# A change to a kernel

A Trainium2 kernel in raw Bass for eight cores. Each change is traced through the code before it is run; then its result is given, and at the end why.

## The inputs

From the reference program:

~~~python
kernel_name = 'mk_recurrent_d1_jaxref_1024_a8fac0'
~~~

The reference program's inputs, by name, type and shape, before any split over the cores:

~~~text
L0_attn_hidden_states: float32 [16, 2048, 1024]
L0_attn_x0_mu: float32 [1024]
L0_attn_x0_w: float32 [160, 1024]
L0_attn_x2_w: float32 [1024, 160]
L0_attn_x_bias: float32 [5, 1024]
L0_attn_r_w: float32 [512, 1024]
L0_attn_w_w1: float32 [64, 1024]
L0_attn_w_w2: float32 [512, 64]
L0_attn_w_b2: float32 [512]
L0_attn_k_w: float32 [512, 1024]
L0_attn_v_w: float32 [1024, 1024]
L0_attn_g_w: float32 [1024, 1024]
L0_attn_bonus: float32 [4, 128]
L0_attn_gn_w: float32 [1024]
L0_attn_gn_b: float32 [1024]
L0_attn_o_w: float32 [1024, 1024]
L0_ffn_w_gate: int32 [3072, 1024]
L0_ffn_w_up: int32 [3072, 1024]
L0_ffn_w_down: int32 [1024, 3072]
~~~

## The kernel

This version passes the check below. Parts that the changes do not touch are left out, as marked.

~~~python
import numpy as np
import concourse.bass as bass
import concourse.mybir as mybir
from concourse.bass_utils import run_bass_kernel_spmd
F32 = mybir.dt.float32
BF16 = mybir.dt.bfloat16
I32 = mybir.dt.int32
U8 = mybir.dt.uint8
AF = mybir.ActivationFunctionType
ALU = mybir.AluOpType
AX = mybir.AxisListType
B, L, D = 16, 2048, 1024
NCORES = 8
SPC = B // NCORES
T = 512
NMT = L // T
NST = T // 128
TH = T // 2
NC = D // 128
KD, VD, NH, DK, DV, CH = 512, 1024, 4, 128, 256, 32
GLR, LR, HHID = 64, 32, 3072
NHC = HHID // 128
EPS = 1e-5
INV127 = 1.0 / 127.0
NCH = T // CH
W33 = NCH * 33
def host_consts():
    t = np.arange(128)
    sel = np.tile((t[:, None] < t[None, :]).astype(np.uint8), (1, NH))
    ident = np.zeros((128, 64), np.int32)
    ident[t, t // 2] = np.where(t % 2, 0x3F800000, 0x3F80)
    return {"c_ident": ident, "c_sel": sel}
IR, IW, IK, IV, IG = 0, 1, 2, 3, 4
X0_ORDER = [IR, IK, IV, IG, IW]
def host_weights(inp):
    d = {}
    def lhsT_tiles(w):
        o, i = w.shape
        return np.ascontiguousarray(w.T.reshape(i // 128, 128, o).transpose(1, 0, 2))
    def halves(w):
        return np.stack([lhsT_tiles(w[0:512]), lhsT_tiles(w[512:1024])])
# ... lines 42 to 67 left out
    wd = np.asarray(inp["L0_ffn_w_down"])
    gu = np.stack([wg.reshape(NHC, 128, NC, 128).transpose(0, 3, 2, 1),
                   wu.reshape(NHC, 128, NC, 128).transpose(0, 3, 2, 1)], axis=2)
    d["w_gu"] = np.ascontiguousarray(gu)
    d["w_fd"] = np.ascontiguousarray(
        wd.T.reshape(NHC, 128, 2, 512).transpose(2, 1, 0, 3))
    return d
WSHAPES = {
# ... lines 76 to 80 left out
    "w_w2": ([65, KD], F32), "w_u": ([128, NH], F32),
    "w_gn": ([1, 4, 512], F32),
    "w_x0mu": ([128, NC], F32),
    "w_gu": ([NHC, 128, 2, NC, 128], I32), "w_fd": ([2, 128, NHC, 512], I32),
    "c_ident": ([128, 64], I32), "c_sel": ([128, NH * 128], U8),
}
N_MT = SPC * NMT
LAST = N_MT - 1
NGU = 6
RING = ["r", "k", "v0", "v1", "g0", "g1", "o0", "o1"]
LAST_CAST_GU = [3 if h < 4 else 2 + (h + h // 4) % 4 for h in range(NHC)]
LAST_CAST_RING = [3, 3, 3, 3, 4, 4, 1, 1]
LAST_CAST_WD = [[0, 0, 0, 0], [0, 0, 0, 0]]
LAST_CAST = 5
MIX_POS = {IW: 0, IR: 1, IK: 2, IV: 3, IG: 4}
XIN_SLOT = {IW: 0, IR: 1, IK: 0, IV: 1, IG: 0}
def tally(uses):
    casts = plain = kept = 0
    for i, last in uses:
        if i <= last:
            casts += 1
            kept += i == last
        else:
            plain += 1
    return casts, plain, kept
def gu_counts(it, hc):
    return tally([(i, LAST_CAST_GU[h]) for i in range(it + 1)
                  for h in range(hc % NGU, NHC, NGU) if (i, h) <= (it, hc)])
def ring_counts(it, j):
    return tally([(i, LAST_CAST_RING[h]) for i in range(it + 1)
                  for h in range(j % 4, 8, 4) if (i, h) <= (it, j)])
def wd_counts(it, half, g):
    return tally([(i, LAST_CAST_WD[h][g]) for i in range(it + 1)
                  for h in range(2) if (i, h) <= (it, half)])
def build_program():
    nc = bass.Bass("TRN2", target_bir_lowering=False,
                   dynamic_dma_scratch_size=8192)
    x_d = nc.dram_tensor("x", [SPC, L, D], F32, kind="ExternalInput").ap()
    out_d = nc.dram_tensor("out", [SPC, L, D], F32, kind="ExternalOutput").ap()
    wdr = {n: nc.dram_tensor(n, shp, dt, kind="ExternalInput").ap()
           for n, (shp, dt) in WSHAPES.items()}
    kept_gu = nc.dram_tensor("kept_gu", [NHC, 128, 2, NC, 128], BF16).ap()
    kept_ring = nc.dram_tensor("kept_ring", [8, 128, NC, 512], BF16).ap()
    kept_wd = nc.dram_tensor("kept_wd", [2, 4, 128, 6, 512], BF16).ap()
    ring_src = [wdr["w_r"], wdr["w_k"], wdr["w_v"][0], wdr["w_v"][1],
                wdr["w_g"][0], wdr["w_g"][1], wdr["w_o"][0], wdr["w_o"][1]]
    A = nc.alloc_sbuf_tensor
    sb_ring = A("sb_ring", [128, 4, NC, 512], BF16)
# ... lines 129 to 131 left out
    sb_wx2 = A("sb_wx2", [128, 5, 2, 128], BF16)
    sb_ww2 = A("sb_ww2", [65, KD], BF16)
    sb_u = A("sb_u", [128, NH], BF16)
    sb_gnw = A("sb_gnw", [128, D], BF16)
    sb_gnb = A("sb_gnb", [128, D], BF16)
    sb_x0mu = A("sb_x0mu", [128, NC], F32)
    sb_xb = A("sb_xb", [128, 5, NC], F32)
    sb_id = A("sb_id", [128, 128], BF16)
    sb_sel = A("sb_sel", [128, NH * 128], U8)
    sb_smask = A("sb_smask", [128, W33], BF16)
    sb_wd = A("sb_wd", [128, NHC, 512], BF16)
    sb_gu = A("sb_gu", [128, NGU, 2, NC, 128], BF16)
    sb_hall = A("sb_hall", [128, NHC, T], BF16)
    sb_xnT = A("sb_xnT", [128, NC, T], BF16)
    sb_dT = A("sb_dT", [128, NC, T], BF16)
    sb_xin = A("sb_xin", [128, 2, NC, T], BF16)
    sb_v = A("sb_v", [128, NST, VD], BF16)
    sb_gate = A("sb_gate", [128, NST, VD], BF16)
    sb_q = A("sb_q", [128, NH, T], BF16)
    sb_k = A("sb_k", [128, NH, T], BF16)
# ... lines 152 to 157 left out
    sb_wc = A("sb_wc", [128, NH, NCH, 33], F32)
    sb_x5 = A("sb_x5", [128, 2, T], BF16)
    sb_h1 = A("sb_h1", [65, T], BF16)
    sb_scr = A("sb_scr", [128, 2, 512], BF16)
# ... lines 162 to 173 left out
    sb_bs = A("sb_bs", [128, NH, 6], F32)
    sb_mv = A("sb_mv", [128, NH, 2], F32)
    sb_ve = A("sb_ve", [128, NH], F32)
    sb_rs = A("sb_rs", [128, NH], F32)
    sb_mh = A("sb_mh", [128, NH], F32)
    dT_f = sb_dT[:].rearrange("p c t -> p (c t)")
    o_sb = dT_f[:, 0:2048].bitcast(F32)
    z_sb = dT_f[:, 2048:3072]
    xnt = [dT_f[:, 3072:4096], sb_x5[:].rearrange("p s t -> p (s t)")]
    x_ln = [sb_xin[:, 1].rearrange("p c t -> p (c t)")[:, 2048 * j:2048 * (j + 1)
                                                      ].bitcast(F32)
            for j in range(2)]
    res = [sb_xin[:, 0].rearrange("p c t -> p (c t)")[:, 2048 * j:2048 * (j + 1)
                                                     ].bitcast(F32)
           for j in range(2)]
    x_first = x_ln + res
    res = res + [b[:].rearrange("p h t -> p (h t)").bitcast(F32)
                 for b in (sb_ke, sb_k)]
    sg_sb = sb_x64[:].rearrange("p h t -> p (h t)").bitcast(F32)
# ... lines 193 to 198 left out
    x5_v = sb_ksT[:].rearrange("p h t -> p (h t)")
    x5_rep = {IR: x5_r, IK: x5_k, IV: x5_v, IG: x5_r}
    x5_src = {IR: sb_x5[0:32, 0, :], IK: sb_x5[32:64, 0, :],
              IV: sb_x5[64:96, 0, :], IG: sb_x5[96:128, 0, :]}
    gn_ones = sb_hall[0:1, 19, 0:128]
    gn_rows = sb_hall[0:1, 20:24, :]
    dd4 = sb_dd[:].rearrange("p h (b c) -> p (h b) c", c=4)
    PB = [nc.alloc_psum_tensor("PB%d" % i, [128, 512], F32) for i in range(8)]
    GB = [PB[0], PB[2]]
    UB = [PB[1], PB[3]]
    PM = PB[4:8]
# ... lines 210 to 216 left out
    def S(name):
        if name not in sems:
            sems[name] = nc.alloc_semaphore(name)
        return sems[name]
    (d_id, d_cst, d_x0w, d_x2w, d_w2c, d_gn) = (
        S("d_" + n) for n in ("id", "cst", "x0w", "x2w", "w2c", "gn"))
    d_x = [S("d_x0"), S("d_x1")]
    d_res = [S("d_res%d" % t) for t in range(NST)]
    d_out = [S("d_out%d" % t) for t in range(NST)]
    d_gu = [S("d_gu%d" % i) for i in range(NGU)]
    d_ring = [S("d_ring%d" % i) for i in range(4)]
    d_wd = [S("d_wd%d" % i) for i in range(4)]
    l_gu = [S("l_gu%d" % i) for i in range(NGU)]
    l_ring = [S("l_ring%d" % i) for i in range(4)]
    l_wd = [S("l_wd%d" % i) for i in range(4)]
    k_gu = [S("k_gu%d" % i) for i in range(NGU)]
    k_ring = [S("k_ring%d" % i) for i in range(4)]
    k_wd = [S("k_wd%d" % i) for i in range(4)]
    (a_stat, a_x5, a_silu, a_h1, a_q, a_k, a_we, a_exE, a_exI, a_exS, a_dd,
     a_v, a_g, a_D, a_ksT, a_ogT) = (S("a_" + n) for n in (
         "stat", "x5", "silu", "h1", "q", "k", "we", "exE", "exI", "exS", "dd",
         "v", "g", "D", "ksT", "ogT"))
    (v_init, v_xnt, v_xnT, v_xin0, v_mx, v_xin, v_h, v_qk, v_dg, v_scan, v_suf,
     v_fac, v_S, v_o, v_sel, v_bn, v_og, v_sg, v_out) = (
         S("v_" + n) for n in (
             "init", "xnt", "xnT", "xin0", "mx", "xin", "h", "qk", "dg", "scan",
             "suf", "fac", "S", "o", "sel", "bn", "og", "sg", "out"))
    (t_xn, t_gu, t_x0, t_mx, t_w1, t_r, t_k, t_w2, t_dg, t_v, t_g, t_mt, t_ks,
     t_ow, t_wd, t_D, t_og, t_O) = (S("t_" + n) for n in (
         "xn", "gu", "x0", "mx", "w1", "r", "k", "w2", "dg", "v", "g", "mt",
         "ks", "ow", "wd", "D", "og", "O"))
    p_ln, p_gn, p_mean, p_msq, p_var, p_ve = (
        S("p_" + n) for n in ("ln", "gn", "mean", "msq", "var", "ve"))
    d_rep = {n: S("d_rep%d" % n) for n in (IR, IK, IV, IG)}
    d_xp = [S("d_xp0"), S("d_xp1")]
    p_init, v_lbn = S("p_init"), S("v_lbn")
    d_sel, v_ones, t_gnb, a_gnb, a_wx = (S("d_sel"), S("v_ones"), S("t_gnb"), S("a_gnb"), S("a_wx"))
    with nc.Block() as pre:
# ... lines 255 to 258 left out
        def _(e):
            for j in range(NST):
                e.sem_clear(first_x[j])
                e.dma_start(x_first[j], x_d[0, j * 128:(j + 1) * 128, :]
                            ).then_inc(first_x[j], 16)
            for s_ in all_sems[:n_sp]:
                e.sem_clear(s_)
        @pre.gpsimd
        def _(e):
            for s_ in all_sems[n_sp::4]:
                e.sem_clear(s_)
        @pre.scalar
        def _(e):
            e.sem_clear(d_id)
            e.dma_start(sb_id[:].bitcast(I32), wdr["c_ident"]).then_inc(d_id, 16)
            for s_ in all_sems[n_sp + 1::4]:
                e.sem_clear(s_)
        @pre.vector
        def _(e):
            for s_ in all_sems[n_sp + 2::4]:
                e.sem_clear(s_)
        @pre.tensor
        def _(e):
            for s_ in all_sems[n_sp + 3::4]:
                e.sem_clear(s_)
    def tok(it, t):
        s, m = divmod(it, NMT)
        return s, slice(m * T + t * 128, m * T + (t + 1) * 128)
    def out_banks(it, t):
        return PB[2:4] if it == LAST and t == 2 else P_o
    def d_unit(u):
        return (u % 4, u // 4)
    def sync_program(e):
        def load_x(it, j):
            n = 4 * it + j
            s, ts = tok(it, j)
            if j < 2:
                e.wait_ge(t_v, 8 * it)
            else:
                e.wait_ge(v_xnt, n - 1)
            e.dma_start(x_ln[j % 2], x_d[s, ts, :]).then_inc(d_x[j % 2], 16)
        def load_res(it, t):
            s, ts = tok(it, t)
            if t < 2:
                e.wait_ge(t_g, 8 * (it + 1))
            else:
                e.wait_ge(t_D, 8 * it + 5)
            e.dma_start(res[t], x_d[s, ts, :]).then_inc(d_res[t], 16)
        def store_out(it, t):
            s, ts = tok(it, t)
            e.wait_ge(v_out, 4 * it + t + 1)
            if it == LAST and t == 3:
                e.dma_start(out_d[s, ts, 0:512], res[t][:, 0:512]
                            ).then_inc(d_out[t], 16)
                e.wait_ge(v_out, 4 * it + t + 2)
                e.dma_start(out_d[s, ts, 512:1024], res[t][:, 512:1024]
                            ).then_inc(d_out[t], 16)
                return
            e.dma_start(out_d[s, ts, :], res[t]).then_inc(d_out[t], 16)
        def replicate_x5(it, n):
            if n == IG:
                e.wait_ge(t_mx, 10 * it + 2 * MIX_POS[IR] + 2)
            else:
                e.wait_ge(a_x5, it + 1)
            for j in range(4):
                e.dma_start(x5_rep[n][32 * j:32 * j + 32, :], x5_src[n]
                            ).then_inc(d_rep[n], 16)
        def keep_gu(it, hc):
            if it != LAST_CAST_GU[hc]:
                return
            e.wait_ge(d_gu[hc % NGU], 16 * gu_counts(it, hc)[0])
            e.dma_start(kept_gu[hc], sb_gu[:, hc % NGU]
                        ).then_inc(k_gu[hc % NGU], 16)
        def keep_ring(it, j):
            if it != LAST_CAST_RING[j]:
                return
            e.wait_ge(d_ring[j % 4], 32 * ring_counts(it, j)[0])
            e.dma_start(kept_ring[j], sb_ring[:, j % 4]
                        ).then_inc(k_ring[j % 4], 16)
        def keep_wd(it, half, g):
            if it != LAST_CAST_WD[half][g]:
                return
            e.wait_ge(d_wd[g], 32 * wd_counts(it, half, g)[0])
            e.dma_start(kept_wd[half, g], sb_wd[:, 6 * g:6 * g + 6, :]
                        ).then_inc(k_wd[g], 16)
        e.dma_start(sb_sel[:], wdr["c_sel"]).then_inc(d_sel, 16)
        for it in range(N_MT):
            nxt = it + 1 < N_MT
            keep_gu(it, 4)
            keep_gu(it, 5)
            replicate_x5(it, IR)
            replicate_x5(it, IK)
            replicate_x5(it, IV)
            for hc in range(6, 9):
                keep_gu(it, hc)
            replicate_x5(it, IG)
            keep_gu(it, 9)
            keep_ring(it, 2)
# ... lines 357 to 394 left out
        for t in range(NST):
            e.wait_ge(d_out[t], 16 * (N_MT + t // 3))
    def pool_program(e):
        def cast_gu(it, hc):
            if it > LAST_CAST_GU[hc]:
                return
            n = it * NHC + hc
            sl = hc % NGU
            if n >= NGU:
                e.wait_ge(t_gu, n - NGU + 1)
                kept = gu_counts(*divmod(n - NGU, NHC))[2]
                if kept:
                    e.wait_ge(k_gu[sl], 16 * kept)
            e.dma_start(sb_gu[:, sl], wdr["w_gu"][hc],
                        max_dma_last_dim=8192).then_inc(d_gu[sl], 16)
        def cast_ring(it, j, p):
            if it > LAST_CAST_RING[j]:
                return
            sl = j % 4
            if p:
                e.dma_start(sb_ring[:, sl, 4:8], ring_src[j][:, 4:8],
                            max_dma_last_dim=8192).then_inc(d_ring[sl], 16)
                return
            if j < 2 and it:
                e.wait_ge(t_g, 8 * it - 4 + 4 * j)
            elif j < 4 and it:
                e.wait_ge(t_O, 4 * it)
            elif j == 4:
                e.wait_ge(t_r, it + 1)
            elif j == 5:
                e.wait_ge(t_k, it + 1)
            elif j >= 6:
                e.wait_ge(t_v, 8 * it + 4 * (j - 5))
            kept = ring_counts(it, j)[2] - (it == LAST_CAST_RING[j])
            if kept:
                e.wait_ge(k_ring[sl], 16 * kept)
            e.dma_start(sb_ring[:, sl, 0:4], ring_src[j][:, 0:4],
                        max_dma_last_dim=8192).then_inc(d_ring[sl], 16)
        def cast_wd(it, half, g, p):
            if it > LAST_CAST_WD[half][g]:
                return
            c0 = 6 * g + 3 * p
            if p:
                e.dma_start(sb_wd[:, c0:c0 + 3, :],
                            wdr["w_fd"][half, :, c0:c0 + 3, :],
                            max_dma_last_dim=8192).then_inc(d_wd[g], 16)
                return
            k = 2 * it + half
            if k:
                if g < 3:
                    e.wait_ge(t_wd, 3 * (k - 1) + g + 1)
                else:
                    e.wait_ge(t_D, 4 * k)
            kept = wd_counts(it, half, g)[2] - (it == LAST_CAST_WD[half][g])
            if kept:
                e.wait_ge(k_wd[g], 16 * kept)
            e.dma_start(sb_wd[:, c0:c0 + 3, :],
                        wdr["w_fd"][half, :, c0:c0 + 3, :],
                        max_dma_last_dim=8192).then_inc(d_wd[g], 16)
        def ln_rstd(it, j):
            n = 4 * it + j
            st = sb_ls[:, j, :]
            lr = sb_lr[:, j, :]
            if it == 0:
                e.wait_ge(v_lbn, j + 1)
                e.tensor_scalar(out=lr[:, 3:4], in0=lr[:, 1:2], scalar1=EPS,
                                scalar2=None, op0=ALU.add).then_inc(p_var, 1)
                e.wait_ge(p_var, n + 1)
                e.tensor_tensor(out=lr[:, 4:5], in0=lr[:, 3:4],
                                in1=sb_mh[:, 0:1], op=ALU.pow).then_inc(p_ln, 1)
                return
            stats = n - 3
            e.wait_ge(a_stat, stats)
            e.wait_ge(v_xnt, n - 3)
            e.tensor_scalar(out=lr[:, 0:1], in0=st[:, 0:1], scalar1=1.0 / D,
                            scalar2=None, op0=ALU.mult)
            e.tensor_scalar(out=lr[:, 1:2], in0=st[:, 1:2], scalar1=1.0 / D,
                            scalar2=EPS, op0=ALU.mult, op1=ALU.add
                            ).then_inc(p_mean, 1)
            e.wait_ge(p_mean, stats)
            e.tensor_tensor(out=lr[:, 2:3], in0=lr[:, 0:1], in1=lr[:, 0:1],
                            op=ALU.mult).then_inc(p_msq, 1)
            e.wait_ge(p_msq, stats)
            e.tensor_tensor(out=lr[:, 3:4], in0=lr[:, 1:2], in1=lr[:, 2:3],
                            op=ALU.subtract).then_inc(p_var, 1)
            e.wait_ge(p_var, n + 1)
            e.tensor_tensor(out=lr[:, 4:5], in0=lr[:, 3:4], in1=sb_mh[:, 0:1],
                            op=ALU.pow).then_inc(p_ln, 1)
        def gn_rstd(it, t):
            n = 4 * it + t
            e.wait_ge(v_bn, n + 1)
            if n:
                e.wait_ge(v_og, n)
            e.tensor_scalar(out=sb_ve[:], in0=sb_mv[:, :, 1], scalar1=EPS,
                            scalar2=None, op0=ALU.add).then_inc(p_ve, 1)
            e.wait_ge(p_ve, n + 1)
            e.tensor_tensor(out=sb_rs[:], in0=sb_ve[:], in1=sb_mh[:],
                            op=ALU.pow).then_inc(p_gn, 1)
# ... lines 493 to 495 left out
        ln_rstd(0, 0)
        e.dma_start(sb_wx0[:], wdr["w_x0"]).then_inc(d_x0w, 16)
        ln_rstd(0, 1)
        e.dma_start(gn_rows, wdr["w_gn"]).then_inc(d_gn, 16)
        ln_rstd(0, 2)
        cast_gu(0, 2)
        ln_rstd(0, 3)
        e.dma_start(sb_wx2[:], wdr["w_x2"]).then_inc(d_x2w, 16)
        e.dma_start(sb_ww1[:], wdr["w_w1"]).then_inc(d_x2w, 16)
        cast_gu(0, 3)
        cast_ring(0, 0, 0)
        cast_ring(0, 0, 1)
        cast_gu(0, 4)
        cast_gu(0, 5)
        e.dma_start(sb_ww2[:], wdr["w_w2"]).then_inc(d_w2c, 16)
        e.dma_start(sb_u[:], wdr["w_u"]).then_inc(d_w2c, 16)
        cast_gu(0, 6)
        cast_gu(0, 7)
# ... lines 514 to 532 left out
        cast_gu(0, 19)
        cast_wd(0, 0, 0, 0)
        cast_gu(0, 20)
        cast_ring(0, 5, 0)
# ... lines 537 to 539 left out
        cast_gu(0, 23)
        cast_wd(0, 0, 0, 1)
        for g in range(1, 4):
            cast_wd(0, 0, g, 0)
            cast_wd(0, 0, g, 1)
        for it in range(N_MT):
            nxt = it + 1 < N_MT
            if it:
                for hc in range(4 if it == 1 else NGU, 8):
                    cast_gu(it, hc)
                for j in range(2, 6):
                    for p in range(2):
                        cast_ring(it, j, p)
                        cast_gu(it, 4 * j + 2 * p)
                        cast_gu(it, 4 * j + 2 * p + 1)
            else:
                for j in (6, 7):
                    cast_ring(0, j, 0)
                    cast_ring(0, j, 1)
            if it == 1:
                for j in (6, 7):
                    cast_ring(1, j, 0)
                    cast_ring(1, j, 1)
            if nxt:
                ln_rstd(it + 1, 0)
                if it:
                    for hc in range(NGU):
                        cast_gu(it + 1, hc)
            for t in range(NST):
                if nxt and t < 3:
                    ln_rstd(it + 1, t + 1)
                gn_rstd(it, t)
                if t == 1:
                    for g in range(4):
                        cast_wd(it, 1, g, 0)
                        cast_wd(it, 1, g, 1)
                if t == 2 and it == 0:
                    for hc in range(4):
                        cast_gu(1, hc)
                if t == 2 and nxt:
                    for j in (0, 1):
                        cast_ring(it + 1, j, 0)
                        cast_ring(it + 1, j, 1)
    def scalar_program(e):
        def load_gu(it, hc):
            if it >= N_MT or it <= LAST_CAST_GU[hc]:
                return
            sl = hc % NGU
            kept = gu_counts(it, hc)[2]
            if it <= LAST_CAST + 1:
                e.wait_ge(k_gu[sl], 16 * kept)
            e.dma_start(sb_gu[:, sl], kept_gu[hc]).then_inc(l_gu[sl], 16)
        def load_ring(it, j):
            if it >= N_MT or it <= LAST_CAST_RING[j]:
                return
            sl = j % 4
            kept = ring_counts(it, j)[2]
            if it <= LAST_CAST + 1:
                e.wait_ge(k_ring[sl], 16 * kept)
            e.dma_start(sb_ring[:, sl], kept_ring[j]).then_inc(l_ring[sl], 16)
        def load_wd(it, half, g):
            if it >= N_MT or it <= LAST_CAST_WD[half][g]:
                return
            k = 2 * it + half
            if g < 3:
                e.wait_ge(t_wd, 3 * (k - 1) + g + 1)
            if it <= LAST_CAST + 1:
                e.wait_ge(k_wd[g], 16 * wd_counts(it, half, g)[2])
            e.dma_start(sb_wd[:, 6 * g:6 * g + 6, :], kept_wd[half, g]
                        ).then_inc(l_wd[g], 16)
        def ln_stat(it, j):
            n = 4 * it + j
            src = x_ln[j % 2]
            e.wait_ge(d_x[j % 2], 16 * (n // 2))
            e.wait_ge(p_ln, n - 3)
            e.wait_ge(v_h, NHC * it)
            e.drain()
            e.activation(out=junk, in_=src, func=AF.Copy,
                         bias=0.0, scale=1.0, accum_out=sb_ls[:, j, 0:1])
            e.drain()
            e.activation(out=junk, in_=src, func=AF.Square,
                         accum_out=sb_ls[:, j, 1:2]).then_inc(a_stat, 1)
        def silu_gu(it, hc):
            p = hc % 2
            n = it * NHC + hc
            e.wait_ge(t_gu, n + 1)
            if n >= 2:
                e.wait_ge(v_h, n - 1)
            e.activation(out=sb_scr[:, p, :], in_=GB[p][:], func=AF.Silu,
                         bias=0.0, scale=INV127).then_inc(a_silu, 1)
            load_gu(*divmod(n + NGU, NHC))
        def silu_down(it, u):
            t, half = d_unit(u)
            e.wait_ge(t_D, 8 * it + u + 1)
            if u == 0 and it:
                e.wait_ge(v_sg, 4 * it)
            e.activation(out=gff[:, t * D + half * 512:t * D + half * 512 + 512],
                         in_=PB[u % 2][:], func=AF.Silu, bias=0.0, scale=INV127
                         ).then_inc(a_D, 1)
        def copy_ksT(it, t):
            e.wait_ge(t_ks, 4 * it + t + 1)
            e.activation(out=sb_ksT[:].rearrange("p h t -> p (h t)"),
                         in_=P_tr[:, 0:512], func=AF.Copy, bias=0.0, scale=1.0
                         ).then_inc(a_ksT, 1)
        def copy_ogT(it, t):
            n = 4 * it + t
            e.wait_ge(t_og, n + 1)
            if n:
                e.wait_ge(t_O, n)
            e.activation(out=sb_ogT[:].rearrange("p c t -> p (c t)"), in_=P_og,
                         func=AF.Copy, bias=0.0, scale=1.0).then_inc(a_ogT, 1)
# ... lines 651 to 681 left out
        e.activation(out=sb_ls[:, 0, :], in_=sb_mh[:, 0:2], func=AF.Silu)
        e.dma_start(sb_x0mu[:], wdr["w_x0mu"]).then_inc(d_cst, 16)
        e.dma_start(sb_xb[:], wdr["w_xb"]).then_inc(d_cst, 16)
        for j in range(NST):
            e.wait_ge(t_xn, j + 1)
# ... lines 687 to 689 left out
        def copy_gn(k):
            dst = (sb_gnw, sb_gnb)[k // 2][:]
            e.wait_ge(t_gnb, k + 1)
            e.activation(out=dst[:, 512 * (k % 2):512 * (k % 2) + 512],
                         in_=PM[k % 2][:], func=AF.Copy, bias=0.0, scale=1.0
                         ).then_inc(a_gnb, 1)
# ... lines 696 to 706 left out
        for it in range(N_MT):
# ... lines 708 to 747 left out
            for hc in range(14, 17):
                silu_gu(it, hc)
                load_wd(it, 0, hc - 14)
            decay_exps(it)
            for half in range(2):
                for t in range(NST):
                    e.wait_ge(t_v, 8 * it + 4 * half + t + 1)
                    if half == 0 and t == 0 and it:
                        e.wait_ge(v_o, 4 * it)
                    e.activation(out=sb_v[:, t, half * 512:half * 512 + 512],
                                 in_=PM[t][:], func=AF.Copy, bias=0.0, scale=1.0
                                 ).then_inc(a_v, 1)
                if half == 0:
                    load_wd(it, 0, 3)
                    silu_gu(it, 17)
                    silu_gu(it, 18)
            for hc in range(19, 24):
                silu_gu(it, hc)
                if hc in (20, 22):
                    load_ring(it, hc // 2 - 4)
            if nxt:
                ln_stat(it + 1, 0)
            for half in range(2):
                if half == 1:
# ... lines 772 to 777 left out
            for t in range(NST):
                if nxt and t < 3:
                    ln_stat(it + 1, t + 1)
                if t >= 2:
                    copy_ogT(it, t - 2)
                silu_down(it, 2 * t)
                if t < 3:
                    copy_ksT(it, t + 1)
                elif not nxt:
                    copy_ogT(it, 2)
                    copy_ogT(it, 3)
                if t == 1:
                    for g in range(3):
                        load_wd(it, 1, g)
                silu_down(it, 2 * t + 1)
                if t == 1:
                    load_wd(it, 1, 3)
            if nxt:
                copy_ogT(it, 2)
                silu_gu(it + 1, 0)
                copy_ogT(it, 3)
                silu_gu(it + 1, 1)
    def vector_program(e):
        def make_h(it, hc):
            p = hc % 2
            n = it * NHC + hc
            e.wait_ge(a_silu, n + 1)
            if hc == 0 and it:
                e.wait_ge(t_D, 8 * it)
            e.scalar_tensor_tensor(out=sb_hall[:, hc, :], in0=UB[p][:],
                                   scalar=INV127, in1=sb_scr[:, p, :],
                                   op0=ALU.mult, op1=ALU.mult).then_inc(v_h, 1)
        def ln_xnt(it, j):
            n = 4 * it + j
            e.wait_ge(p_ln, n + 1)
            if n >= 2:
                e.wait_ge(t_xn, n - 1)
            e.tensor_scalar(out=xnt[j % 2],
                            in0=x_ln[j % 2] if it else x_first[j],
                            scalar1=sb_lr[:, j, 0:1], op0=ALU.subtract,
                            scalar2=sb_lr[:, j, 4:5], op1=ALU.mult
                            ).then_inc(v_xnt, 1)
        def copy_xnT(it, j):
            n = 4 * it + j
            e.wait_ge(t_xn, n + 1)
            if j == 0 and it:
                e.wait_ge(t_gu, NHC * it)
            e.tensor_copy(out=sb_xnT[:, :, j * 128:(j + 1) * 128],
                          in_=P_tr.rearrange("p (c t) -> p c t", c=NC)
                          ).then_inc(v_xnT, 1)
# ... lines 828 to 850 left out
        def mix_half(it, n, half):
# ... lines 852 to 854 left out
            if half == 0:
# ... lines 856 to 864 left out
                elif n == IV:
                    e.wait_ge(t_r, it + 1)
                else:
                    e.wait_ge(t_k, it + 1)
            for j in range(4):
# ... lines 870 to 874 left out
        def mix_sum(it, n):
            p = XIN_SLOT[n]
            e.drain()
            e.tensor_tensor(out=sb_xin[:, p], in0=sb_xin[:, p], in1=sb_xnT[:],
                            op=ALU.add).then_inc(v_xin, 1)
        def bcast(g):
            return g.unsqueeze(2).broadcast_to([128, NH * NCH, CH])
        def chunks(x):
            return x[:].rearrange("p h (c j) -> p (h c) j", j=CH)
        def flat(x):
            return x[:].rearrange("p h t -> p (h t)")
        def qk_product(it):
            e.wait_ge(a_q, 4 * it + 4)
            e.wait_ge(a_k, 4 * it + 4)
            if it:
                e.wait_ge(t_mt, 4 * it)
            e.tensor_tensor(out=flat(sb_x64), in0=flat(sb_q), in1=flat(sb_k),
                            op=ALU.mult).then_inc(v_qk, 1)
        def clear_pads(it):
            e.memset(sb_wc[:, :, :, 0:1], 0.0)
        def copy_diag(it):
            e.wait_ge(t_dg, it + 1)
            e.tensor_copy(out=sb_diag[:], in_=PM[3][:, 0:16]).then_inc(v_dg, 1)
        def factors(it):
            for h in range(NH):
                e.wait_ge(a_we, 4 * it + h + 1)
                w1d = sb_wc[:, h].rearrange("p c j -> p (c j)")
                e.tensor_tensor_scan(out=w1d, data0=sb_smask[:], data1=w1d,
                                     initial=0.0, op0=ALU.mult, op1=ALU.add
                                     ).then_inc(v_scan, 1)
            e.drain()
            if it:
                e.wait_ge(t_og, 4 * it)
            for h in range(NH):
                e.tensor_tensor(out=suf[:, h], in0=sb_wc[:, h, :, 1:33],
                                in1=sb_wc[:, h, :, 32:33].broadcast_to(
                                    [128, NCH, 32]),
# ... lines 912 to 925 left out
            e.tensor_tensor(out=sb_Gs[:, :, 1:2], in0=dd4[:, :, 2:3],
                            in1=dd4[:, :, 3:4], op=ALU.mult)
            e.drain()
            e.tensor_tensor(out=sb_Gp[:, :, 3:4], in0=sb_Gp[:, :, 2:3],
                            in1=dd4[:, :, 2:3], op=ALU.mult)
# ... lines 931 to 941 left out
            def half_blocks(x, half):
                return x[:].rearrange("p h (b f j) -> p (h b) f j", f=2, j=64
                                      )[:, :, half, :].rearrange(
                                          "p b (c j) -> p b c j", j=CH)
# ... lines 946 to 958 left out
        def select_scores(it, t):
            e.wait_ge(t_mt, 4 * it + t + 1)
            if it == 0 and t == 0:
                e.wait_ge(d_sel, 16)
            e.copy_predicated(out=sb_mt[:].rearrange("p h t -> p (h t)"),
                              mask=sb_sel[:], data=P_mt[:]).then_inc(v_sel, 1)
        def update_state(it, t):
            e.wait_ge(t_ow, 4 * it + t + 1)
            for h in range(NH):
                e.scalar_tensor_tensor(
                    out=sb_S[:, h, :], in0=sb_S[:, h, :],
                    scalar=sb_GS[:, 4 * h + t:4 * h + t + 1],
                    in1=P_w[h // 2][:, 256 * (h % 2):256 * (h % 2) + 256],
                    op0=ALU.mult, op1=ALU.add)
            e.drain()
            e.tensor_copy(out=sb_Sb[:].rearrange("p h v -> p (h v)"),
                          in_=sb_S[:].rearrange("p h v -> p (h v)")
                          ).then_inc(v_S, 1)
        def evac_o(it, t):
            for h in range(NH):
                i = e.scalar_tensor_tensor(
                    out=o_sb[:, 256 * h:256 * h + 256],
                    in0=sb_v[:, t, 256 * h:256 * h + 256],
                    scalar=sb_diag[:, 4 * t + h:4 * t + h + 1],
                    in1=P_o[h // 2][:, 256 * (h % 2):256 * (h % 2) + 256],
                    op0=ALU.mult, op1=ALU.add)
            i.then_inc(v_o, 1)
        def group_stats(it, t):
            e.drain()
            for h in range(NH):
                e.bn_stats(out=sb_bs[:, h, :], in_=o_sb[:, 256 * h:256 * h + 256])
            e.drain()
            for h in range(NH):
                i = e.bn_aggr(out=sb_mv[:, h, :], in_=sb_bs[:, h, :])
            i.then_inc(v_bn, 1)
# ... lines 994 to 1011 left out
        def output(it, t):
# ... lines 1013 to 1038 left out
            i.then_inc(v_sg, 1)
            e.drain()
            e.wait_ge(d_res[t], 16 * (it + 1))
            e.tensor_tensor(out=res[t], in0=res[t], in1=sg_sb[:, :],
# ... lines 1043 to 1045 left out
        def first_stat(j):
            e.wait_ge(d_x[j] if j < 2 else d_xp[j - 2], 16)
            e.bn_stats(out=sb_bs[:, 2 * (j % 2), :], in_=x_first[j][:, 0:512])
            e.bn_stats(out=sb_bs[:, 2 * (j % 2) + 1, :],
                       in_=x_first[j][:, 512:1024])
            e.drain()
            e.bn_aggr(out=sb_lr[:, j, 0:2],
                      in_=sb_bs[:, 2 * (j % 2):2 * (j % 2) + 2, :].rearrange(
                          "p a b -> p (a b)")).then_inc(v_lbn, 1)
# ... lines 1055 to 1057 left out
        first_stat(2)
        ln_xnt(0, 1)
        first_stat(3)
        ln_xnt(0, 2)
        ln_xnt(0, 3)
        shift_and_xin0(0)
        make_h(0, 0)
        make_h(0, 1)
        e.memset(sb_h1[64:65, :], 1.0)
        e.memset(sb_smask[:], 1.0)
        e.drain()
        e.memset(sb_smask[:].rearrange("p (c j) -> p c j", j=33)[:, :, 0:1], 0.0)
        e.memset(sb_mt[:].rearrange("p h t -> p (h t)"), 0.0)
        e.memset(sb_Gp[:].rearrange("p b c -> p (b c)"), 1.0)
        e.memset(sb_Gs[:].rearrange("p b c -> p (b c)"), 1.0)
        e.memset(sb_G64[:].rearrange("p b c -> p (b c)"), 1.0)
        e.memset(sb_S[:].rearrange("p h v -> p (h v)"), 0.0)
        e.memset(sb_Sb[:].rearrange("p h v -> p (h v)"), 0.0)
        e.drain().then_inc(v_init, 1)
        for it in range(N_MT):
            nxt = it + 1 < N_MT
            mix_half(it, IW, 0)
            make_h(it, 2)
# ... lines 1081 to 1141 left out
    def tensor_program(e):
        def warm(k):
            for _ in range(k):
                e.matmul(PM[0][:, 0:128], sb_id[:], sb_id[:], start=True,
                         stop=True)
        def xn_transpose(it, j):
            n = 4 * it + j
            e.wait_ge(v_xnt, n + 1)
            if it:
                e.wait_ge(a_ksT, 4 * (it - 1) + j + 1)
            elif j >= 2:
                e.wait_ge(v_xnT, n - 1)
            dst = P_tr if it else P_first[j % 2]
            for c in range(NC):
                i = e.transpose(dst[:, c * 128:(c + 1) * 128],
                                xnt[j % 2][:, c * 128:(c + 1) * 128], sb_id[:])
            i.then_inc(t_xn, 1)
        def gate_up(it, hc):
            p = hc % 2
            n = it * NHC + hc
            sl = n % NGU
            casts, plain, _ = gu_counts(it, hc)
            if it <= LAST_CAST_GU[hc]:
                e.wait_ge(d_gu[sl], 16 * casts)
            else:
                e.wait_ge(l_gu[sl], 16 * plain)
            if hc < 2:
                e.wait_ge(v_xnT, 4 * (it + 1))
                if it:
                    e.wait_ge(a_D, 8 * it - 1)
                    e.wait_ge(v_sel, 4 * it)
            else:
                e.wait_ge(v_h, n - 1)
            for c in range(NC):
                e.matmul(GB[p][:], sb_gu[:, sl, 0, c, :], sb_xnT[:, c, :],
                         start=(c == 0), stop=(c == NC - 1))
            if hc == 0 and it:
                e.wait_ge(a_D, 8 * it)
            for c in range(NC):
                i = e.matmul(UB[p][:], sb_gu[:, sl, 1, c, :], sb_xnT[:, c, :],
                             start=(c == 0), stop=(c == NC - 1))
            i.then_inc(t_gu, 1)
        def wait_ring(it, j):
            casts, plain, _ = ring_counts(it, j)
            if it <= LAST_CAST_RING[j]:
                e.wait_ge(d_ring[j % 4], 32 * casts)
            else:
                e.wait_ge(l_ring[j % 4], 16 * plain)
        def wait_wd(it, half, g):
            casts, plain, _ = wd_counts(it, half, g)
            if it <= LAST_CAST_WD[half][g]:
                e.wait_ge(d_wd[g], 32 * casts)
            else:
                e.wait_ge(l_wd[g], 16 * plain)
        def mix_round(it, n, half):
            if half:
                e.wait_ge(v_mx, 40 * it + 8 * MIX_POS[n] + 4)
            elif n != IW:
                e.wait_ge(d_rep[n], 64 * (it + 1))
            for j in range(4):
                if n == IW:
                    x5 = sb_x5[32 * j:32 * j + 32, 1, :]
                else:
                    x5 = x5_rep[n][32 * j:32 * j + 32, :]
                i = e.matmul(PM[j][:], sb_wx2[32 * j:32 * j + 32, n, half, :],
                             x5, start=True, stop=True,
                             tile_position=(32 * j, 0))
            i.then_inc(t_mx, 1)
        def wait_xin(it, n):
            e.wait_ge(v_xin, 5 * it + MIX_POS[n] + 1)
        def scores(it, t):
            if t == 0:
                e.wait_ge(v_fac, it + 1)
                e.wait_ge(v_h, NHC * (it + 1))
            else:
                e.wait_ge(v_sel, 4 * it + t)
            b = 128 * t
# ... lines 1219 to 1242 left out
        def ks_transpose(it, t):
            if t == 0:
                e.wait_ge(v_h, NHC * (it + 1))
            elif it + 1 < N_MT:
                e.wait_ge(v_xnT, 4 * (it + 1) + t)
            else:
                e.wait_ge(a_ksT, 4 * it + t)
            for h in range(NH):
                i = e.transpose(P_tr[:, h * 128:(h + 1) * 128],
                                sb_ks[:, h, 128 * t:128 * t + 128], sb_id[:])
            i.then_inc(t_ks, 1)
        def out_and_kv(it, t):
# ... lines 1255 to 1261 left out
            for h in range(NH):
                po = P_o[h // 2][:, 256 * (h % 2):256 * (h % 2) + 256]
                vv = sb_v[:, t, h * 256:(h + 1) * 256]
                if t == 0:
                    e.wait_ge(a_g, 8 * it + 5 + h // 2)
                e.matmul(po, sb_mt[:, h, :], vv, start=True, stop=False,
                         skip_group_check=True)
                e.matmul(po, sb_qt[:, h, 128 * t:128 * t + 128], sb_Sb[:, h, :],
                         start=False, stop=True, skip_group_check=True)
            for h in range(NH):
                pw = P_w[h // 2][:, 256 * (h % 2):256 * (h % 2) + 256]
# ... lines 1273 to 1277 left out
            i.then_inc(t_ow, 1)
        def down_first(it, u):
            t, half = d_unit(u)
            if u >= 2:
                e.wait_ge(a_D, 8 * it + u - 1)
            for hc in range(12):
                if hc % 6 == 0 and t == 0:
                    wait_wd(it, half, hc // 6)
                i = e.matmul(PB[u % 2][:], sb_hall[:, hc, 128 * t:128 * t + 128],
                             sb_wd[:, hc, :], start=(hc == 0), stop=False,
                             skip_group_check=True)
                if t == 3 and hc % 6 == 5:
                    i.then_inc(t_wd, 1)
        def down_second(it, u):
            t, half = d_unit(u)
            for hc in range(12, NHC):
                if hc % 6 == 0 and t == 0:
                    wait_wd(it, half, hc // 6)
                i = e.matmul(PB[u % 2][:], sb_hall[:, hc, 128 * t:128 * t + 128],
                             sb_wd[:, hc, :], start=False, stop=(hc == NHC - 1),
                             skip_group_check=True)
                if t == 3 and hc == 17:
                    i.then_inc(t_wd, 1)
            i.then_inc(t_D, 1)
        def og_transpose(it, t):
            s = min(t + 2, 3)
            e.wait_ge(v_og, 4 * it + t + 1)
            e.wait_ge(v_S, 4 * it + s + 1)
            if t == 3 or (it == LAST and t == 2):
                e.wait_ge(a_ogT, 4 * it + t)
            for c in range(NC):
                i = e.transpose(P_og[:, c * 128:(c + 1) * 128],
                                sb_gate[:, t, c * 128:(c + 1) * 128], sb_id[:])
            i.then_inc(t_og, 1)
        def out_proj(it, t):
            po = out_banks(it, t)
            e.wait_ge(a_ogT, 4 * it + t + 1)
            e.wait_ge(v_o, 4 * it + min(t + 2, 3) + 1)
            if it == LAST and t == 2:
                e.wait_ge(a_ksT, 4 * it + 4)
                e.wait_ge(v_sel, 4 * it + 4)
            elif it == LAST and t == 3:
                e.wait_ge(v_sg, 4 * it + 2)
            elif t >= 2:
                e.wait_ge(v_sg, 4 * it + t)
            for half in range(2):
                wait_ring(it, 6 + half)
                for c in range(NC):
                    i = e.matmul(po[half][:], sb_ogT[:, c, :],
                                 sb_ring[:, 2 + half, c, :], start=(c == 0),
                                 stop=(c == NC - 1), skip_group_check=True)
                if it == LAST and t == 3 and half == 0:
                    i.then_inc(t_O, 1)
            i.then_inc(t_O, 1)
# ... lines 1332 to 1336 left out
        def spread_gn(k):
            if k:
                e.wait_ge(a_gnb, k)
            for j in range(2):
                e.matmul(PM[j][:], gn_ones, gn_rows[:, k + j, :], start=True,
                         stop=True).then_inc(t_gnb, 1)
# ... lines 1343 to 1348 left out
        for it in range(N_MT):
# ... lines 1350 to 1466 left out
            gate_up(it, 23)
            wait_xin(it, IG)
            for half in range(2):
                wait_ring(it, 4 + half)
# ... lines 1471 to 1544 left out
~~~

## The check

Each version is built for the chip and then run in the instruction-level simulator with its race detector on. The run must end, and the outputs must be finite and agree with the reference within bounds. A version can fail by a data race, a semaphore race, a deadlock, NaN or inf, wrong values, a read of memory that it has not written, or a refusal by the build. The simulator fills memory that was never written with NaN and refuses most reads of bytes that still belong to an earlier tile.

## Change 1, to the kernel above

~~~diff
--- before.py
+++ after.py
@@ -87,10 +87,10 @@
 N_MT = SPC * NMT
 LAST = N_MT - 1
 NGU = 6
+NWD = 5
 RING = ["r", "k", "v0", "v1", "g0", "g1", "o0", "o1"]
 LAST_CAST_GU = [3 if h < 4 else 2 + (h + h // 4) % 4 for h in range(NHC)]
 LAST_CAST_RING = [3, 3, 3, 3, 4, 4, 1, 1]
-LAST_CAST_WD = [[0, 0, 0, 0], [0, 0, 0, 0]]
 LAST_CAST = 5
 MIX_POS = {IW: 0, IR: 1, IK: 2, IV: 3, IG: 4}
 XIN_SLOT = {IW: 0, IR: 1, IK: 0, IV: 1, IG: 0}
@@ -109,12 +109,14 @@
 def ring_counts(it, j):
     return tally([(i, LAST_CAST_RING[h]) for i in range(it + 1)
                   for h in range(j % 4, 8, 4) if (i, h) <= (it, j)])
-def wd_counts(it, half, g):
-    return tally([(i, LAST_CAST_WD[h][g]) for i in range(it + 1)
-                  for h in range(2) if (i, h) <= (it, half)])
+def wd_index(it, half, g):
+    return 8 * it + 4 * half + g
+def wd_counts(n):
+    uses = range(n % NWD, n + 1, NWD)
+    return sum(m < 8 for m in uses), sum(m >= 8 for m in uses)
 def build_program():
     nc = bass.Bass("TRN2", target_bir_lowering=False,
-                   dynamic_dma_scratch_size=8192)
+                   dynamic_dma_scratch_size=4096)
     x_d = nc.dram_tensor("x", [SPC, L, D], F32, kind="ExternalInput").ap()
     out_d = nc.dram_tensor("out", [SPC, L, D], F32, kind="ExternalOutput").ap()
     wdr = {n: nc.dram_tensor(n, shp, dt, kind="ExternalInput").ap()
@@ -138,8 +140,7 @@
     sb_xb = A("sb_xb", [128, 5, NC], F32)
     sb_id = A("sb_id", [128, 128], BF16)
     sb_sel = A("sb_sel", [128, NH * 128], U8)
-    sb_smask = A("sb_smask", [128, W33], BF16)
-    sb_wd = A("sb_wd", [128, NHC, 512], BF16)
+    sb_wd = A("sb_wd", [128, NWD, 6, 512], BF16)
     sb_gu = A("sb_gu", [128, NGU, 2, NC, 128], BF16)
     sb_hall = A("sb_hall", [128, NHC, T], BF16)
     sb_xnT = A("sb_xnT", [128, NC, T], BF16)
@@ -180,6 +181,7 @@
     o_sb = dT_f[:, 0:2048].bitcast(F32)
     z_sb = dT_f[:, 2048:3072]
     xnt = [dT_f[:, 3072:4096], sb_x5[:].rearrange("p s t -> p (s t)")]
+    smask = sb_x5[:].rearrange("p s t -> p (s t)")[:, 0:W33]
     x_ln = [sb_xin[:, 1].rearrange("p c t -> p (c t)")[:, 2048 * j:2048 * (j + 1)
                                                       ].bitcast(F32)
             for j in range(2)]
@@ -225,13 +227,13 @@
     d_out = [S("d_out%d" % t) for t in range(NST)]
     d_gu = [S("d_gu%d" % i) for i in range(NGU)]
     d_ring = [S("d_ring%d" % i) for i in range(4)]
-    d_wd = [S("d_wd%d" % i) for i in range(4)]
+    d_wd = [S("d_wd%d" % i) for i in range(NWD)]
     l_gu = [S("l_gu%d" % i) for i in range(NGU)]
     l_ring = [S("l_ring%d" % i) for i in range(4)]
-    l_wd = [S("l_wd%d" % i) for i in range(4)]
+    l_wd = [S("l_wd%d" % i) for i in range(NWD)]
     k_gu = [S("k_gu%d" % i) for i in range(NGU)]
     k_ring = [S("k_ring%d" % i) for i in range(4)]
-    k_wd = [S("k_wd%d" % i) for i in range(4)]
+    k_wd = [S("k_wd%d" % i) for i in range(8)]
     (a_stat, a_x5, a_silu, a_h1, a_q, a_k, a_we, a_exE, a_exI, a_exS, a_dd,
      a_v, a_g, a_D, a_ksT, a_ogT) = (S("a_" + n) for n in (
          "stat", "x5", "silu", "h1", "q", "k", "we", "exE", "exI", "exS", "dd",
@@ -288,6 +290,12 @@
         return PB[2:4] if it == LAST and t == 2 else P_o
     def d_unit(u):
         return (u % 4, u // 4)
+    def wait_down_done(e, n):
+        k, g = divmod(n, 4)
+        if g < 3:
+            e.wait_ge(t_wd, 3 * k + g + 1)
+        else:
+            e.wait_ge(t_D, 4 * k + 4)
     def sync_program(e):
         def load_x(it, j):
             n = 4 * it + j
@@ -336,11 +344,12 @@
             e.dma_start(kept_ring[j], sb_ring[:, j % 4]
                         ).then_inc(k_ring[j % 4], 16)
         def keep_wd(it, half, g):
-            if it != LAST_CAST_WD[half][g]:
+            if it:
                 return
-            e.wait_ge(d_wd[g], 32 * wd_counts(it, half, g)[0])
-            e.dma_start(kept_wd[half, g], sb_wd[:, 6 * g:6 * g + 6, :]
-                        ).then_inc(k_wd[g], 16)
+            n = wd_index(it, half, g)
+            e.wait_ge(d_wd[n % NWD], 32 * wd_counts(n)[0])
+            e.dma_start(kept_wd[half, g], sb_wd[:, n % NWD]
+                        ).then_inc(k_wd[n], 16)
         e.dma_start(sb_sel[:], wdr["c_sel"]).then_inc(d_sel, 16)
         for it in range(N_MT):
             nxt = it + 1 < N_MT
@@ -431,26 +440,16 @@
             e.dma_start(sb_ring[:, sl, 0:4], ring_src[j][:, 0:4],
                         max_dma_last_dim=8192).then_inc(d_ring[sl], 16)
         def cast_wd(it, half, g, p):
-            if it > LAST_CAST_WD[half][g]:
+            if it:
                 return
             c0 = 6 * g + 3 * p
-            if p:
-                e.dma_start(sb_wd[:, c0:c0 + 3, :],
-                            wdr["w_fd"][half, :, c0:c0 + 3, :],
-                            max_dma_last_dim=8192).then_inc(d_wd[g], 16)
-                return
-            k = 2 * it + half
-            if k:
-                if g < 3:
-                    e.wait_ge(t_wd, 3 * (k - 1) + g + 1)
-                else:
-                    e.wait_ge(t_D, 4 * k)
-            kept = wd_counts(it, half, g)[2] - (it == LAST_CAST_WD[half][g])
-            if kept:
-                e.wait_ge(k_wd[g], 16 * kept)
-            e.dma_start(sb_wd[:, c0:c0 + 3, :],
+            n = wd_index(it, half, g)
+            if n >= NWD and p == 0:
+                wait_down_done(e, n - NWD)
+                e.wait_ge(k_wd[n - NWD], 16)
+            e.dma_start(sb_wd[:, n % NWD, 3 * p:3 * p + 3, :],
                         wdr["w_fd"][half, :, c0:c0 + 3, :],
-                        max_dma_last_dim=8192).then_inc(d_wd[g], 16)
+                        max_dma_last_dim=8192).then_inc(d_wd[n % NWD], 16)
         def ln_rstd(it, j):
             n = 4 * it + j
             st = sb_ls[:, j, :]
@@ -556,6 +555,8 @@
                 for j in (6, 7):
                     cast_ring(0, j, 0)
                     cast_ring(0, j, 1)
+                cast_wd(0, 1, 0, 0)
+                cast_wd(0, 1, 0, 1)
             if it == 1:
                 for j in (6, 7):
                     cast_ring(1, j, 0)
@@ -570,7 +571,7 @@
                     ln_rstd(it + 1, t + 1)
                 gn_rstd(it, t)
                 if t == 1:
-                    for g in range(4):
+                    for g in range(1, 4):
                         cast_wd(it, 1, g, 0)
                         cast_wd(it, 1, g, 1)
                 if t == 2 and it == 0:
@@ -598,15 +599,16 @@
                 e.wait_ge(k_ring[sl], 16 * kept)
             e.dma_start(sb_ring[:, sl], kept_ring[j]).then_inc(l_ring[sl], 16)
         def load_wd(it, half, g):
-            if it >= N_MT or it <= LAST_CAST_WD[half][g]:
+            if it == 0:
                 return
-            k = 2 * it + half
-            if g < 3:
-                e.wait_ge(t_wd, 3 * (k - 1) + g + 1)
-            if it <= LAST_CAST + 1:
-                e.wait_ge(k_wd[g], 16 * wd_counts(it, half, g)[2])
-            e.dma_start(sb_wd[:, 6 * g:6 * g + 6, :], kept_wd[half, g]
-                        ).then_inc(l_wd[g], 16)
+            n = wd_index(it, half, g)
+            wait_down_done(e, n - NWD)
+            if it == 1:
+                e.wait_ge(k_wd[n - 8], 16)
+                if n - NWD < 8:
+                    e.wait_ge(k_wd[n - NWD], 16)
+            e.dma_start(sb_wd[:, n % NWD], kept_wd[half, g]
+                        ).then_inc(l_wd[n % NWD], 16)
         def ln_stat(it, j):
             n = 4 * it + j
             src = x_ln[j % 2]
@@ -759,6 +761,7 @@
                                  ).then_inc(a_v, 1)
                 if half == 0:
                     load_wd(it, 0, 3)
+                    load_wd(it, 1, 0)
                     silu_gu(it, 17)
                     silu_gu(it, 18)
             for hc in range(19, 24):
@@ -891,7 +894,11 @@
             e.tensor_tensor(out=flat(sb_x64), in0=flat(sb_q), in1=flat(sb_k),
                             op=ALU.mult).then_inc(v_qk, 1)
         def clear_pads(it):
+            e.wait_ge(d_rep[IG], 64 * (it + 1))
             e.memset(sb_wc[:, :, :, 0:1], 0.0)
+            e.memset(smask, 1.0)
+            e.drain()
+            e.memset(smask.rearrange("p (c j) -> p c j", j=33)[:, :, 0:1], 0.0)
         def copy_diag(it):
             e.wait_ge(t_dg, it + 1)
             e.tensor_copy(out=sb_diag[:], in_=PM[3][:, 0:16]).then_inc(v_dg, 1)
@@ -899,7 +906,7 @@
             for h in range(NH):
                 e.wait_ge(a_we, 4 * it + h + 1)
                 w1d = sb_wc[:, h].rearrange("p c j -> p (c j)")
-                e.tensor_tensor_scan(out=w1d, data0=sb_smask[:], data1=w1d,
+                e.tensor_tensor_scan(out=w1d, data0=smask, data1=w1d,
                                      initial=0.0, op0=ALU.mult, op1=ALU.add
                                      ).then_inc(v_scan, 1)
             e.drain()
@@ -1064,9 +1071,6 @@
         make_h(0, 0)
         make_h(0, 1)
         e.memset(sb_h1[64:65, :], 1.0)
-        e.memset(sb_smask[:], 1.0)
-        e.drain()
-        e.memset(sb_smask[:].rearrange("p (c j) -> p c j", j=33)[:, :, 0:1], 0.0)
         e.memset(sb_mt[:].rearrange("p h t -> p (h t)"), 0.0)
         e.memset(sb_Gp[:].rearrange("p b c -> p (b c)"), 1.0)
         e.memset(sb_Gs[:].rearrange("p b c -> p (b c)"), 1.0)
@@ -1188,11 +1192,14 @@
             else:
                 e.wait_ge(l_ring[j % 4], 16 * plain)
         def wait_wd(it, half, g):
-            casts, plain, _ = wd_counts(it, half, g)
-            if it <= LAST_CAST_WD[half][g]:
-                e.wait_ge(d_wd[g], 32 * casts)
+            n = wd_index(it, half, g)
+            casts, plain = wd_counts(n)
+            if it == 0:
+                e.wait_ge(d_wd[n % NWD], 32 * casts)
             else:
-                e.wait_ge(l_wd[g], 16 * plain)
+                e.wait_ge(l_wd[n % NWD], 16 * plain)
+        def wd_slot(it, half, g):
+            return sb_wd[:, wd_index(it, half, g) % NWD]
         def mix_round(it, n, half):
             if half:
                 e.wait_ge(v_mx, 40 * it + 8 * MIX_POS[n] + 4)
@@ -1284,7 +1291,8 @@
                 if hc % 6 == 0 and t == 0:
                     wait_wd(it, half, hc // 6)
                 i = e.matmul(PB[u % 2][:], sb_hall[:, hc, 128 * t:128 * t + 128],
-                             sb_wd[:, hc, :], start=(hc == 0), stop=False,
+                             wd_slot(it, half, hc // 6)[:, hc % 6, :],
+                             start=(hc == 0), stop=False,
                              skip_group_check=True)
                 if t == 3 and hc % 6 == 5:
                     i.then_inc(t_wd, 1)
@@ -1294,7 +1302,8 @@
                 if hc % 6 == 0 and t == 0:
                     wait_wd(it, half, hc // 6)
                 i = e.matmul(PB[u % 2][:], sb_hall[:, hc, 128 * t:128 * t + 128],
-                             sb_wd[:, hc, :], start=False, stop=(hc == NHC - 1),
+                             wd_slot(it, half, hc // 6)[:, hc % 6, :],
+                             start=False, stop=(hc == NHC - 1),
                              skip_group_check=True)
                 if t == 3 and hc == 17:
                     i.then_inc(t_wd, 1)
~~~

### Trace

1. Hunks in order.
- Constants: `NWD = 5` is added and `LAST_CAST_WD` goes.
- `wd_index` gives 8·it + 4·half + g. `wd_counts(n)` counts casts (m < 8) and plain loads (m >= 8) in slot n % 5. Scratch goes from 8192 to 4096.
- `sb_smask` goes. `sb_wd` becomes [128, 5, 6, 512].
- `smask` is a view of the first 528 elements of `sb_x5`.
- Semaphores: five `d_wd`, five `l_wd`, eight `k_wd`.
- `wait_down_done` is new, on `t_wd` and `t_D`.
- `keep_wd` and `cast_wd` use slots. The pool's half 1, g 0 cast moves earlier and the t == 1 loop becomes `range(1, 4)`.
- `load_wd` is rewritten. Scalar gains `load_wd(it, 1, 0)` after `load_wd(it, 0, 3)`.
- `clear_pads` waits on `d_rep[IG]` and fills `smask`; `factors` reads it; the start-up memsets go.
- `wait_wd` and the down matmuls take the slot.

2. Space. `sb_wd` goes from 24·512·2 = 24576 to 5·6·512·2 = 30720 bytes per partition, +6144. Scratch gives back 4096 and `sb_smask` 16·33·2 = 1056. Growth is 992 bytes. Several allocations are left out, so no total can be formed. The growth is small, and nothing printed points to a refusal.

3. Is the completion formula right? `t_wd` gets three increments per half: two from `down_first` at t == 3 (hc 5, 11) and one from `down_second` at hc == 17. `t_D` gets four per half. For n = 5, k = 1, g = 1, `wait_down_done` waits `t_wd` >= 5. For n = 7, it waits `t_D` >= 8. Each threshold is the last reader of that group, and the Trainium skill's TensorE page states that matmuls start and end in program order. The formula closes.

4. Casts in iteration 0. n = 0..4 use slots 0..4 with no wait. n = 5 goes to slot 0 after `t_wd` >= 1 and `k_wd[0]` >= 16; n = 6 to slot 1 after `t_wd` >= 2 and `k_wd[1]`; n = 7 to slot 2 after `t_wd` >= 3 and `k_wd[2]`. The two DMAs of a cast give 32. For n = 5, `wd_counts` returns (2, 0), so tensor waits 64. The next cast in a slot cannot start before the keep that waited on the earlier 32, so the counts stay separate. On the pool, g 0 of half 1 is cast once: its early call replaces the one dropped by `range(1, 4)`.

5. Loads in iteration 1, taken once each. n = 8 goes to slot 3 (waits `t_D` >= 4, `k_wd[0]`, `k_wd[3]`); n = 9 to slot 4 (`t_wd` >= 4, `k_wd[1]`, `k_wd[4]`); n = 10 to slot 0; n = 11 to slot 1; n = 12 to slot 2 (`t_D` >= 8, `k_wd[4]`, `k_wd[7]`). n = 13 goes to slot 3 after n = 8 is used up, `t_wd` >= 7. Every overwritten slot is released by readers and by the keep, and each kept copy is awaited before its first read. These waits hold if each load is issued exactly once.

6. Is each load issued once? The scalar loop has, at half == 0 of the `sb_v` loop, `load_wd(it, 0, 3)` and the added `load_wd(it, 1, 0)`. Further down, under `if t == 1:`, stands `for g in range(3):` with `load_wd(it, 1, g)`. No hunk alters that loop, unlike its counterpart on the pool. Its first trip is g = 0, so `load_wd(it, 1, 0)` runs twice in each iteration from 1 on. `load_wd` returns early only at it == 0, so the repeat does issue a DMA.

7. Trace of the repeat at it = 1. n = 12, slot 2. First call: waits `t_D` >= 8, `k_wd[4]` and `k_wd[7]`, then writes `sb_wd[:, 2]` with `l_wd[2]` +16. Second call: the same waits, all met already, then the same slot and +16 again. `wait_down_done` looks at n - 5 = 7, an older use, and says nothing about the first DMA or the readers of n = 12. Scalar never waits on `l_wd[2]`, so the second write is not ordered after the first DMA's completion. The skill's DMA page says that DMAs on one queue are not ordered in their writes; only the completion semaphore orders them.

8. Could tensor-side waits order it after all? Before the repeat, scalar has passed `silu_down(it, 2)`, that is `t_D` >= 8·it + 3. Tensor reads slot 2 in units 4 to 7 as g 0 of half 1. `down_first(1, 4)` waits `a_D` >= 11, raised by `silu_down(1, 2)`, which precedes the repeat; and `wait_wd(1, 1, 0)` asks `l_wd[2]` >= 16, which the first load alone gives. So the matmuls on `wd_slot(1, 1, 0)` may run while the second DMA writes the same bytes. The contents are equal, both being `kept_wd[1, 0]`, yet the accesses are unordered. This is a data race.

9. Counts after it. `l_wd[2]` ends iteration 1 at 32. n = 17 (it 2, half 0, g 1) is slot 2; `wd_counts(17)` gives plain = 2, so tensor waits 32, already met by the repeat. It could read n = 12's weights in place of n = 17's. That is a semaphore fault and possibly wrong values, but later, in iteration 2. At unit 4 of iteration 1 the wait for 16 can also be met by a mix of both DMAs' increments; the unordered second write is there by then as well.

10. Does `smask` overlap `sb_x5` users safely? `clear_pads` waits `d_rep[IG]`, whose DMA follows `t_mx` >= 10·it + 4, after both IW rounds and the IR copies have been used. The IK and IV copies read rows 32..95 of slot 0 and complete under their own semaphores. Where vector calls `clear_pads` relative to `mix_half` lies in left-out lines. No finding rests on it.

11. `smask` first read: `clear_pads` writes ones, drains, then zeroes the pads. In the passing code the `sb_wc` pad memset came last in the same call and fed the same scans, so whatever separates the two there also covers the new memset; those calling lines are left out. The next writers of `sb_x5` are `ln_xnt` for odd j on vector itself, and the x5 activations, which follow the next iteration's transposes.

12. Weighing. The duplicate `load_wd(it, 1, 0)` is certain on every schedule from iteration 1, before any output store of that iteration. The race detector should meet the unordered rewrite of slot 2, against the first load or against the unit 4 matmuls, before the miscounted `l_wd[2]` matters in iteration 2. A semaphore race report is the nearest alternative. The forecast is a data race.

Verdict before the run: it fails with a data race (chance of passing: 4 in 100).

### Result

The version failed with a data race.

~~~text
RaceCondition: Single-core race (core 0)
WRITE(sb_wd) without proper synchronization with prior op WRITE(sb_wd) that updates l_wd2 to 16, but this WRITE only waited on l_wd2 >= 0. Both are SDMA packets (numbered per (queue, engine) ring, over the whole run, in the order their producers registered them): prior is packets on HWDGE queue of Activation (qActDynamicHW) engines 0,1,2,3,4,5,6,7,8,9,10,11,12,13,14,15 (#7 on engine 0); current is packets on HWDGE queue of Activation (qActDynamicHW) engines 0,1,2,3,4,5,6,7,8,9,10,11,12,13,14,15 (#8 on engine 0): same ring (engine 0), but no packet from #7 up to (not including) #8 carries DMB o [cut]
Prior Instruction I-1851 : ACT DMACopy out=[dt.bfloat16@sb_wd_set+6144:[[15360, 128], [1, 3072]]] in=[dt.bfloat16@kept_wd_set+1572864:[[3072, 128], [1, 3072]]] queue=qActDynamicHW mode=Copy oob_is_err=True cce_op=AluOpType.bypass single_packet=False ant_dge_precooked=True  update:S[l_wd2]+=16
Current Instruction I-1934 : ACT DMACopy out=[dt.bfloat16@sb_wd_set+6144:[[15360, 128], [1, 3072]]] in=[dt.bfloat16@kept_wd_set+1572864:[[3072, 128], [1, 3072]]] queue=qActDynamicHW mode=Copy oob_is_err=True cce_op=AluOpType.bypass single_packet=False ant_dge_precooked=True  update:S[l_wd2]+=16
~~~

## Trying a fix

Steps 6 and 7 found it. I-1851 and I-1934 are the two `load_wd(1, 1, 0)` calls, n = 12, slot 2, each adding 16 to `l_wd2`. The loop at `t == 1` should start at g = 1, as the pool's does, because the early call prefetches g 0.

~~~diff
--- before.py
+++ after.py
@@ -791,5 +791,5 @@
                     copy_ogT(it, 3)
                 if t == 1:
-                    for g in range(3):
+                    for g in range(1, 3):
                         load_wd(it, 1, g)
                 silu_down(it, 2 * t + 1)
~~~

Each n from 8 on is now loaded once, so `l_wd[n % NWD]` matches the plain count and each rewrite follows its slot's last reader. The remaining loads wait for `t_wd` >= 7 and 8 in iteration 1, which `down_first(1, 3)` supplies; no threshold is later than before the change. Space does not alter. The `smask` view rests on left-out calls, but the failing run had likely passed them in two iterations. A pass is likely. Chance of passing: 90 in 100.

The patched version passed the check.

The run confirms that one load per use passes, though not on a chip. The try's "Each n from 8 on is now loaded once" is read from the printed calls of `load_wd`; some lines of the scalar loop are left out. The patch cures the fault by removing the repeated DMA, and it gives up no part of the change. Dropping the early `load_wd(it, 1, 0)` instead would undo the earlier load. The forecast's "The remaining loads wait for `t_wd` >= 7 and 8" leaves out g 3, which waits for 9, supplied by `down_second(1, 3)`.

## Why change 1 failed

One ring does not order two writes: the message and the Trainium skill's DMA page agree on that rule. Before the change one call per group was printed, each rewrite held back by the slot's last reader.

The repeated bytes are equal, but a chip is exposed too: the overcount can let n = 17 use stale weights, and increments of both copies can together meet an earlier wait, which the DMA page warns of. Not run on a chip.

The trace in hindsight. The forecast before the first run was right. Step 6 decided it, by comparing the scalar loop with the pool loop that had become `range(1, 4)`; steps 7 and 8 followed the repeat to slot 2. The message settles which pair comes first: the two loads, not the matmuls of step 8. It also confirms that nothing before the repeat waited on `l_wd[2]`, which step 7 asserted although some scalar lines are left out. The overcount of step 9 is not in the patched version: one load per use gives 16 and then 32. Step 4 relied on unseen calls of `keep_wd`; steps 10 and 11 rested on left-out calls of `clear_pads`, where the patched version's run reports no fault.

To carry over. When a change hoists one trip of a loop to an earlier place, check on each engine that the old loop no longer issues it; a repeated DMA both rewrites its slot and overcounts the semaphore that later waits rely on.
